# A change to a kernel

A Trainium2 kernel in Tile for eight cores. Each change is traced through the code before it is run; then its result is given, and at the end why.

## The inputs

From the reference program:

~~~python
kernel_name = 'mk_seq_preln_d1_jaxref_r8_94be7d'
_drawn_inputs = setup_float32
def setup_float32(seed: int=0):
    np.random.seed(seed)
    _w = jnp.asarray
    def _L0_attn_setup():
        import jax, jax.numpy as jnp
        import numpy as np
        D_MODEL = 128
        NUM_HEADS = 16
        DEPTH = D_MODEL // NUM_HEADS
        def _split_heads(t, B, S):
            return t.reshape(B, S, NUM_HEADS, DEPTH).transpose(0, 2, 1, 3)
        key = jax.random.key(0)
        ks = jax.random.split(key, 5)
        B, S = (2, 256)
        scale = 1.0 / np.sqrt(D_MODEL)
        return {'x': jax.random.normal(ks[0], (B, S, D_MODEL), dtype=jnp.float32), 'wq': jax.random.normal(ks[1], (D_MODEL, D_MODEL), dtype=jnp.float32) * scale, 'wk': jax.random.normal(ks[2], (D_MODEL, D_MODEL), dtype=jnp.float32) * scale, 'wv': jax.random.normal(ks[3], (D_MODEL, D_MODEL), dtype=jnp.float32) * scale, 'wo': jax.random.normal(ks[4], (D_MODEL, D_MODEL), dtype=jnp.float32) * scale, 'bo': jnp.zeros((D_MODEL,), dtype=jnp.float32)}
    _L0_attn_in = _L0_attn_setup()
    def _L0_ffn_setup():
        import jax, jax.numpy as jnp
        import numpy as np
        TOP_K = 2
        def _mlp(x, w_fc, w_proj):
            return jnp.square(jax.nn.relu(x @ w_fc.T)) @ w_proj.T
        key = jax.random.key(0)
        ks = jax.random.split(key, 6)
        B, S, D, E = (4, 256, 128, 8)
        d_ff = 4 * D
        x = jax.random.normal(ks[0], (B, S, D), dtype=jnp.float32)
        router_w = jax.random.normal(ks[1], (E, D), dtype=jnp.float32) * 0.02
        w_fc = jax.random.normal(ks[2], (E, d_ff, D), dtype=jnp.float32) * 0.02
        w_proj = jax.random.normal(ks[3], (E, D, d_ff), dtype=jnp.float32) * 0.02
        shared_fc = jax.random.normal(ks[4], (d_ff, D), dtype=jnp.float32) * 0.02
        shared_proj = jax.random.normal(ks[5], (D, d_ff), dtype=jnp.float32) * 0.02
        return {'x': x, 'router_w': router_w, 'w_fc': w_fc, 'w_proj': w_proj, 'shared_fc': shared_fc, 'shared_proj': shared_proj}
    _L0_ffn_in = _L0_ffn_setup()
    _d = {'L0_attn_x': _L0_attn_in['x'], 'L0_attn_wq': _L0_attn_in['wq'], 'L0_attn_wk': _L0_attn_in['wk'], 'L0_attn_wv': _L0_attn_in['wv'], 'L0_attn_wo': _L0_attn_in['wo'], 'L0_attn_bo': _L0_attn_in['bo'], 'L0_ffn_router_w': _L0_ffn_in['router_w'], 'L0_ffn_w_fc': _L0_ffn_in['w_fc'], 'L0_ffn_w_proj': _L0_ffn_in['w_proj'], 'L0_ffn_shared_fc': _L0_ffn_in['shared_fc'], 'L0_ffn_shared_proj': _L0_ffn_in['shared_proj']}
    _x0 = _d['L0_attn_x']
    _d['L0_attn_x'] = jax.random.normal(jax.random.fold_in(jax.random.key(0), 1), (32, 256, 128), dtype=_x0.dtype)
    del _x0
    return _d
def setup_float32(seed=0):
    import zlib
    import numpy as np
    out = dict(_drawn_inputs(seed))
    spreads = {'L0_attn_bo': (0.0, 0.1)}
    factors = {'L0_ffn_router_w': 3.234, 'L0_ffn_w_fc': 3.116, 'L0_ffn_w_proj': 2.854}
    for name, (base, spread) in spreads.items():
        noise = np.random.default_rng([zlib.crc32(name.encode()), seed]).standard_normal(out[name].shape)
        drawn = base * np.exp(spread * noise) if base else spread * noise
        out[name] = jnp.asarray(drawn.astype(out[name].dtype))
    for name, factor in factors.items():
        out[name] = (out[name] * factor).astype(out[name].dtype)
    return out
def setup_inputs():
    return {k: jnp.asarray(v).astype(jnp.bfloat16) for k, v in setup_float32(0).items()}
~~~

## The kernel

This version passes the check below.

~~~python
from concourse import bass, mybir
from concourse.libnrt import PhysicalAddress, get_dma_mask_from_physical, logical_to_physical_core_id
from concourse.masks import make_identity
BF = mybir.dt.bfloat16
F32 = mybir.dt.float32
ACTF = mybir.ActivationFunctionType
ALU = mybir.AluOpType
AX = mybir.AxisListType
NB = 4
D = 128
E = 8
SCALE = 1.0 / (8.0 ** 0.5)
def input_shard_spec():
    cores = ("core_a", "core_b", "hbm")
    return {
        "L0_attn_x": (cores, None, None),
        "L0_ffn_w_fc": (cores, None, None),
        "L0_ffn_w_proj": (cores, None, None),
    }
def _rank0_sends(tc, cc, dst, src, sem):
    for arm in tc.SwitchCoreId([mybir.EngineType.Pool], n=128):
        me = arm.logical % 8
        base = arm.logical - me
        root = _phys(base)
        if me:
            cc.remote_dma(dst[:, me], src, remote_sem=sem, pid=root.pnc, routing_id=root.rid,
                          dma_engine_mask=_mask(arm.logical, base))
        else:
            total = sum(bin(_mask(base + r, base)).count("1") for r in range(1, 8))
            cc.wait_entry_barrier(synchronizes=[dst[:]])
            cc.wait_inc(sem, total, acquire=[dst[:]])
def _phys(logical):
    return PhysicalAddress.from_phys(logical_to_physical_core_id(logical))
def _mask(src, dst):
    return get_dma_mask_from_physical(logical_to_physical_core_id(src), logical_to_physical_core_id(dst))
def kernel(tc, ins, outs):
    nc = tc.nc
    x, out = ins["L0_attn_x"], outs[0]
    with (
        tc.sbuf_pool(name="const", bufs=1) as cp,
        tc.sbuf_pool(name="work", bufs=2) as wp,
        tc.sbuf_pool(name="hid", bufs=4) as hp,
        tc.psum_pool(name="big", bufs=3) as pb,
        tc.psum_pool(name="acc", bufs=1) as pa,
        tc.tile_pool(name="dram", bufs=2, space=bass.MemoryType.DRAM) as dp,
    ):
        nc.scalar.preload_act_table_set("natural_log_exp_and_others")
        x_sb = cp.tile([128, NB, 2, D], BF, name="x_sb")
        wts = {}
        for n in ("wq", "wk", "wv", "wo"):
            wts[n] = cp.tile([D, D], BF, name=n)
        bo_b = cp.tile([128, D], BF, name="bo_b")
        rw = cp.tile([E, D], BF, name="rw")
        fc_nat = cp.tile([128, 2, 4, D], BF, name="fc_nat")
        pj_nat = cp.tile([128, 2, 512], BF, name="pj_nat")
        def ldw(eng, n):
            eng.dma_start(out=wts[n][:], in_=ins["L0_attn_" + n][:, :])
        nc.sync.dma_start(out=x_sb[:, 0], in_=x[0].rearrange("(p t) d -> p t d", t=2))
        ldw(nc.scalar, "wk")
        ldw(nc.sync, "wq")
        ldw(nc.scalar, "wv")
        ident = cp.tile([128, 128], BF, name="ident")
        make_identity(nc, ident[:])
        for b in range(1, NB):
            nc.sync.dma_start(out=x_sb[:, b], in_=x[b].rearrange("(p t) d -> p t d", t=2))
        nc.scalar.dma_start(out=fc_nat[:, 0], in_=ins["L0_ffn_w_fc"][0].rearrange("(p c) d -> p c d", c=4))
        nc.scalar.dma_start(out=pj_nat[:, 0], in_=ins["L0_ffn_w_proj"][0])
        nc.sync.dma_start(out=bo_b[:], in_=ins["L0_attn_bo"][None, :].to_broadcast([128, D]))
        ldw(nc.sync, "wo")
        nc.sync.dma_start(out=rw[:], in_=ins["L0_ffn_router_w"][:, :])
        nc.sync.dma_start(out=fc_nat[:, 1], in_=ins["L0_ffn_shared_fc"].rearrange("(p c) d -> p c d", c=4))
        nc.sync.dma_start(out=pj_nat[:, 1], in_=ins["L0_ffn_shared_proj"][:, :])
        eps = cp.tile([128, 1], F32, name="eps")
        nc.gpsimd.memset(eps[:], 1e-5)
        wqp = cp.tile([128, 2, 2, 128], BF, name="wqp")
        wkp = cp.tile([128, 2, 128], BF, name="wkp")
        nc.gpsimd.memset(wqp[:], 0.0)
        nc.gpsimd.memset(wkp[:], 0.0)
        wq4 = wts["wq"][:].rearrange("p (T g j d) -> p T g j d", T=2, g=4, j=2)
        wk4 = wts["wk"][:].rearrange("p (T gj d) -> p T gj d", T=2, d=8)
        wqp4 = wqp[:].rearrange("p T j (g jj d) -> p T j g jj d", g=4, jj=2)
        kbi = cp.tile([128, 1], F32, name="kbi")
        def consts():
            for j in range(2):
                nc.vector.tensor_copy(out=wqp4[:, :, j, :, j, 0:8], in_=wq4[:, :, :, j, :])
            nc.vector.tensor_copy(out=wkp[:].rearrange("p T (gj d) -> p T gj d", d=16)[:, :, :, 0:8], in_=wk4)
            nc.vector.reduce_sum(out=kbi[:], in_=ident[:].rearrange("p (a c) -> p a c", c=16)[:, :, 8], axis=AX.X)
        vm = cp.tile([128, NB, 2, 16, 9], BF, name="vm")
        nc.gpsimd.memset(vm[:, :, :, :, 8:9], 1.0)
        xb = cp.tile([128, NB, 2, D], F32, name="xb")
        rwT = cp.tile([D, E], BF, name="rwT")
        xnT = cp.tile([128, NB, 2, 128], BF, name="xnT")
        kT = cp.tile([128, 2, NB * 256], BF, name="kT")
        qT = cp.tile([128, 2, 2, NB * 256], BF, name="qT")
        wmine = cp.tile([128, 2, 1024], BF, name="wmine")
        wall = cp.tile([128, 8, 1024], BF, name="wall")
        def fcT(e, c):
            return (wmine[:, 1] if e == E else wall[:, e])[:, c * 128:(c + 1) * 128]
        def pjT(e, c):
            return (wmine[:, 1] if e == E else wall[:, e])[:, 512 + c * 128:512 + (c + 1) * 128]
        every = [cp.tile([128, 8, 2 * D], BF, name=f"every{b}") for b in range(NB)]
        def layernorm(src, dst, nt, tag):
            st = wp.tile([128, nt, 6], F32, tag=tag + "st", name="st")
            mv = wp.tile([128, nt, 2], F32, tag=tag + "mv", name="mv")
            for t in range(nt):
                nc.vector.bn_stats(out=st[:, t], in_=src[:, t])
                nc.vector.bn_aggr(out=mv[:, t], in_=st[:, t])
            rs = wp.tile([128, nt], F32, tag=tag + "rs", name="rs")
            nc.scalar.activation(out=rs[:], in_=mv[:, :, 1], func=ACTF.Ln, bias=eps[:])
            nc.scalar.activation(out=rs[:], in_=rs[:], func=ACTF.Exp, scale=-0.5)
            for t in range(nt):
                nc.vector.tensor_scalar(out=dst[:, t], in0=src[:, t], scalar1=mv[:, t, 0:1], scalar2=rs[:, t:t + 1],
                                        op0=ALU.subtract, op1=ALU.mult)
        xns = {}
        banks = ["m", "yp"]
        def bank_tile(name):
            banks.append(banks.pop(0))
            return pa.tile([128, 512], F32, tag=banks[-1], name=name)
        def pro_ln(b):
            xns[b] = wp.tile([128, 2, D], BF, tag="xn", name="xn", bufs=4)
            layernorm(x_sb[:, b], xns[b], 2, "l1")
        def pro_t(b0, n):
            pp = bank_tile("pp")
            tpv = pp[:].bitcast(BF)
            for b in range(b0, b0 + n):
                for t in range(2):
                    c = 2 * (b - b0) + t
                    nc.tensor.transpose(tpv[:, c * 128:(c + 1) * 128], xns[b][:, t], ident[:])
            nc.vector.tensor_copy(out=xnT[:, b0:b0 + n].rearrange("p b t n -> p (b t n)"), in_=tpv[:, 0:256 * n])
        def pro_k(b):
            xT = xnT[:, b].rearrange("p t n -> p (t n)")
            kp = bank_tile("kp")[:].rearrange("p (T n) -> p T n", T=2)
            for T in range(2):
                nc.tensor.matmul(kp[:, T], lhsT=wkp[:, T], rhs=xT, start=True, stop=True)
            nc.vector.tensor_scalar(out=kT[:, :, 256 * b:256 * b + 256], in0=kp, scalar1=kbi[:], scalar2=None, op0=ALU.add)
        def pro_q(b):
            xT = xnT[:, b].rearrange("p t n -> p (t n)")
            qp = pb.tile([128, 2, 2, 256], F32, tag="big", name="qp")
            for T in range(2):
                for j in range(2):
                    nc.tensor.matmul(qp[:, T, j], lhsT=wqp[:, T, j], rhs=xT, start=True, stop=True)
                act = nc.vector.tensor_copy if (T and b) else nc.scalar.copy
                act(out=qT[:, T, :, 256 * b:256 * b + 256], in_=qp[:, T])
        def pro_v(b):
            xT = xnT[:, b].rearrange("p t n -> p (t n)")
            vp = bank_tile("vp")
            for t in range(2):
                nc.tensor.matmul(vp[:, t * 128:(t + 1) * 128], lhsT=xT[:, t * 128:(t + 1) * 128], rhs=wts["wv"][:], start=True, stop=True)
            nc.vector.tensor_copy(out=vm[:, b, :, :, 0:8], in_=vp[:, 0:256].rearrange("p (t h d) -> p t h d", t=2, d=8))
        def weights(e):
            pv = pj_nat[:, e].rearrange("p (f c) -> p c f", c=4)
            for half in range(2):
                tpv = bank_tile("tpw")[:].bitcast(BF)
                for c in range(4):
                    nc.tensor.transpose(tpv[:, c * 128:(c + 1) * 128], pv[:, c] if half else fc_nat[:, e, c], ident[:])
                nc.vector.tensor_copy(out=wmine[:, e, half * 512:half * 512 + 512], in_=tpv[:, 0:512])
        def router_w():
            rpv = bank_tile("rps")[:].bitcast(BF)
            nc.tensor.transpose(rpv[:, 0:E], rw[:], ident[0:E, 0:E])
            nc.vector.tensor_copy(out=rwT[:], in_=rpv[:, 0:E])
        P_tiles = {}
        def att_scores(b, i):
            T, kt = i // 2, i % 2
            if i == 0:
                P_tiles[b] = wp.tile([128, 2, 16, 256], BF, tag="P", name="P", bufs=3)
            sps = [pb.tile([128, 2, 2, 256], F32, tag="big", name="sp") for _ in range(2)]
            for gp in range(2):
                for gg in range(2):
                    g = 2 * gp + gg
                    r = slice(32 * g, 32 * g + 32)
                    nc.tensor.matmul(sps[gp][:, gg], lhsT=kT[r, T, b * 256 + kt * 128:b * 256 + kt * 128 + 128],
                                     rhs=qT[r, T, :, b * 256:(b + 1) * 256], start=True, stop=True, tile_position=(32 * g, 0))
            for gp in range(2):
                h0 = 8 * T + 4 * gp
                nc.scalar.activation(out=P_tiles[b][:, kt, h0:h0 + 4].rearrange("p h q -> p (h q)"),
                                     in_=sps[gp][:].rearrange("p g j q -> p (g j q)"), func=ACTF.Exp, scale=SCALE)
        x1s = {}
        def att_out(b):
            P = P_tiles[b]
            bt = "yp" if b == 0 else "m"
            nd = pa.tile([128, 2, 16, 9], F32, tag=bt, name="nd")
            for h in range(16):
                for t in range(2):
                    for kt in range(2):
                        nc.tensor.matmul(nd[:, t, h], lhsT=P[:, kt, h, t * 128:(t + 1) * 128], rhs=vm[:, b, kt, h],
                                         start=(kt == 0), stop=(kt == 1))
            rec = wp.tile([128, 2, 16, 1], F32, tag="rec", name="rec")
            nc.vector.reciprocal(out=rec[:], in_=nd[:, :, :, 8:9])
            ctx = wp.tile([128, 2, 16, 8], BF, tag="ctx", name="ctx")
            nc.vector.tensor_mul(out=ctx[:], in0=nd[:, :, :, 0:8], in1=rec[:].to_broadcast([128, 2, 16, 8]))
            cps = pa.tile([128, 512], F32, tag=bt, name="cps")
            cpv = cps[:].bitcast(BF)
            for t in range(2):
                nc.tensor.transpose(cpv[:, t * 128:(t + 1) * 128], ctx[:, t].rearrange("p h d -> p (h d)"), ident[:])
            cT = wp.tile([128, 256], BF, tag="cT", name="cT")
            nc.vector.tensor_copy(out=cT[:], in_=cpv[:, 0:256])
            op = pa.tile([128, 512], F32, tag=bt, name="op")
            for t in range(2):
                nc.tensor.matmul(op[:, t * 128:(t + 1) * 128], lhsT=cT[:, t * 128:(t + 1) * 128], rhs=wts["wo"][:], start=True, stop=True)
            x1 = wp.tile([128, 2, D], F32, tag="x1", name="x1", bufs=3)
            nc.vector.tensor_add(out=x1[:], in0=op[:, 0:256].rearrange("p (t d) -> p t d", t=2), in1=xb[:, b])
            x1s[b] = x1
        ffn_in = {}
        x2s = {}
        def ffn_prep(b):
            bt = "yp" if b == 0 else "m"
            x1 = x1s[b]
            xn = wp.tile([128, 2, D], BF, tag="xn2", name="xn2")
            layernorm(x1, xn, 2, "l2")
            tp = pa.tile([128, 512], F32, tag=bt, name="tp2")
            tpv = tp[:].bitcast(BF)
            for t in range(2):
                nc.tensor.transpose(tpv[:, t * 128:(t + 1) * 128], xn[:, t], ident[:])
            x2T = wp.tile([128, 2, 128], BF, tag="x2T", name="x2T")
            nc.vector.tensor_copy(out=x2T[:], in_=tpv[:, 0:256].rearrange("p (t n) -> p t n", t=2))
            lp = pa.tile([128, 512], F32, tag=bt, name="lp")
            lg = lp[:, 0:16].rearrange("p (t e) -> p t e", t=2)
            for t in range(2):
                nc.tensor.matmul(lg[:, t], lhsT=x2T[:, t], rhs=rwT[:], start=True, stop=True)
            m8 = wp.tile([128, 2, E], F32, tag="m8", name="m8")
            for t in range(2):
                nc.vector.max(out=m8[:, t], in_=lg[:, t])
            dl = wp.tile([128, 2, E], F32, tag="dl", name="dl")
            nc.vector.tensor_sub(out=dl[:], in0=lg, in1=m8[:, :, 0:1].to_broadcast([128, 2, E]))
            mk = wp.tile([128, 2, E], F32, tag="mk", name="mk")
            nc.vector.tensor_tensor(out=mk[:], in0=lg, in1=m8[:, :, 1:2].to_broadcast([128, 2, E]), op=ALU.is_ge)
            ex = wp.tile([128, 2, 2, E], F32, tag="ex", name="ex")
            nc.scalar.activation(out=ex[:, 0], in_=dl[:], func=ACTF.Exp)
            eh = wp.tile([128, 2, E], F32, tag="eh", name="eh")
            nc.scalar.activation(out=eh[:], in_=dl[:], func=ACTF.Exp, scale=0.5)
            nc.vector.tensor_mul(out=ex[:, 1], in0=mk[:], in1=ex[:, 0])
            zs = wp.tile([128, 2, 2], F32, tag="zs", name="zs")
            nc.vector.reduce_sum(out=zs[:], in_=ex[:], axis=AX.X)
            dn = wp.tile([128, 2], F32, tag="dn", name="dn")
            nc.vector.scalar_tensor_tensor(out=dn[:], in0=zs[:, 0], scalar=1e-9, in1=zs[:, 1], op0=ALU.mult, op1=ALU.max)
            nc.scalar.activation(out=dn[:], in_=dn[:], func=ACTF.Ln)
            nc.scalar.activation(out=dn[:], in_=dn[:], func=ACTF.Exp, scale=-0.5)
            nc.vector.tensor_mul(out=mk[:], in0=eh[:], in1=mk[:])
            sq = wp.tile([128, 2, E], BF, tag="sq", name="sq")
            nc.vector.tensor_mul(out=sq[:], in0=mk[:], in1=dn[:].unsqueeze(2).to_broadcast([128, 2, E]))
            xsT = wp.tile([128, 2, E, 128], BF, tag="xsT", name="xsT")
            if b == 0:
                for t in range(2):
                    bp = pb.tile([128, E, 128], F32, tag="big", name="bp")
                    for e in range(E):
                        nc.tensor.matmul(bp[:, e], lhsT=sq[:, t, e:e + 1].to_broadcast([128, 128]), rhs=ident[:], start=True, stop=True)
                    nc.vector.tensor_mul(out=xsT[:, t], in0=x2T[:, t:t + 1].to_broadcast([128, E, 128]), in1=bp[:])
            else:
                sp = pa.tile([128, 512], F32, tag=bt, name="sqp")
                spv = sp[:].bitcast(BF)
                nc.tensor.transpose(spv[0:16, 0:128], sq[:].rearrange("p t e -> p (t e)"), ident[:])
                sqT = wp.tile([16, 128], BF, tag="sqT", name="sqT")
                nc.vector.tensor_copy(out=sqT[:], in_=spv[0:16, 0:128])
                sqd = dp.tile([16, 128], BF, tag="sqd", name="sqd")
                nc.sync.dma_start(out=sqd[:], in_=sqT[:])
                bc = wp.tile([128, 2, E, 128], BF, tag="bc", name="bc")
                nc.sync.dma_start(out=bc[:].rearrange("p t e n -> p (t e n)"),
                                  in_=sqd[:].rearrange("r n -> (r n)").unsqueeze(0).to_broadcast([128, 2048]))
                for t in range(2):
                    nc.vector.tensor_mul(out=xsT[:, t], in0=x2T[:, t:t + 1].to_broadcast([128, E, 128]), in1=bc[:, t])
            x2s[b] = x2T
            yp = pa.tile([128, 2, D], F32, tag="yp", name="yp")
            ffn_in[b] = (xsT, yp)
        def ffn_expert(b, i, e):
            xsT, yp = ffn_in[b]
            hps = pb.tile([128, 4, 256], F32, tag="big", name="hps")
            for c in range(4):
                nc.tensor.matmul(hps[:, c], lhsT=fcT(e, c), rhs=(x2s[b][:] if e == E else xsT[:, :, e]), start=True, stop=True)
            hr = hp.tile([128, 4, 256], BF, tag="hr", name="hr")
            hs = hp.tile([128, 4, 256], BF, tag="hs", name="hs")
            if i % 3 != 1:
                nc.scalar.activation(out=hr[:], in_=hps[:], func=ACTF.Relu)
            else:
                nc.vector.tensor_scalar_max(out=hr[:], in0=hps[:], scalar1=0.0)
            if i % 3 == 1:
                nc.gpsimd.tensor_mul(out=hs[:], in0=hr[:], in1=hr[:])
            else:
                nc.vector.tensor_mul(out=hs[:], in0=hr[:], in1=hr[:])
            hss[b, i] = hs
        hss = {}
        def ffn_y(b, i, e):
            yp = ffn_in[b][1]
            hs = hss[b, i]
            for c in range(4):
                for t in range(2):
                    nc.tensor.matmul(yp[:, t], lhsT=hs[:, c, t * 128:(t + 1) * 128], rhs=pjT(e, c),
                                     start=(i == 0 and c == 0 and t == 0), stop=(i == E and c == 3),
                                     skip_group_check=True)
        yo = cp.tile([128, NB, 2, D], BF, name="yo")
        def ffn_out(b):
            xsT, yp = ffn_in[b]
            nc.vector.tensor_add(out=yo[:, b], in0=yp[:], in1=x1s[b][:])
        order = [E] + list(range(E))
        def sends(b):
            _rank0_sends(tc, cc, every[b], yo[:, b].rearrange("p t d -> p (t d)"), cc.sems[b])
            nc.vector.tensor_copy(out=every[b][:, 0], in_=yo[:, b].rearrange("p t d -> p (t d)"))
            ov = out[:, :, :].rearrange("(r b) (p t) d -> b p r (t d)", r=8, t=2)
            (nc.sync if b % 2 else nc.scalar).dma_start(out=ov[b], in_=every[b][:])
        warm = cp.tile([128, 512], BF, name="warm")
        nc.vector.memset(warm[:], 0.0)
        wps = pa.tile([128, 512], F32, tag="m", name="wps")
        for _ in range(10):
            nc.tensor.matmul(wps[:], lhsT=warm[:, 0:128], rhs=warm[:], start=True, stop=True)
        def send_weights():
            with tc.collective(replica_groups=[list(range(8))], shared_outs=[wall[:]], sems=1) as cw:
                inc = cw.remote_dma_broadcast_einops(wall[:], wmine[:, 0], remote_sem=cw.sems[0], repeat="R p f -> S p R f")
                cw.wait_inc(cw.sems[0], inc, acquire=[wall[:]])
        def early(b):
            for t in range(2):
                nc.gpsimd.tensor_add(out=xb[:, b, t], in0=x_sb[:, b, t], in1=bo_b[:])
        with tc.manual_schedule(engines={mybir.EngineType.DVE}):
            pro_ln(0)
            consts()
            pro_t(0, 1)
            pro_k(0)
            pro_q(0)
            att_scores(0, 0)
            pro_ln(1)
        early(0)
        weights(0)
        send_weights()
        att_scores(0, 1)
        pro_ln(2)
        pro_ln(3)
        pro_t(1, 3)
        pro_k(1)
        pro_q(1)
        att_scores(0, 2)
        att_scores(0, 3)
        pro_v(0)
        router_w()
        banks.remove("yp")
        att_out(0)
        ffn_prep(0)
        pro_k(2)
        pro_q(2)
        pro_v(1)
        pro_k(3)
        pro_q(3)
        weights(1)
        pro_v(2)
        pro_v(3)
        for b in range(1, NB):
            early(b)
        for b in range(NB):
            nc.gpsimd.memset(every[b][:], 0.0)
        ev = []
        for b in range(NB):
            if b:
                ev.append((4 * (b + 1) - 0.5, "B", b, 0))
            for i in range(4):
                if b:
                    ev.append((4 * b + i, "A", b, i))
            for i in range(9):
                p = 9 + (9 * b + i) / 3
                ev.append((p, "C", b, i))
                ev.append((p + 0.7, "Y", b, i))
            ev.append((p + 0.8, "O", b, 0))
        ev.sort()
        with tc.collective(replica_groups=[list(range(8))], shared_outs=[every[b][:] for b in range(NB)], sems=NB) as cc:
            for _, k, b, i in ev:
                if k == "A":
                    att_scores(b, i)
                elif k == "B":
                    att_out(b)
                    ffn_prep(b)
                elif k == "C":
                    ffn_expert(b, i, order[i])
                elif k == "Y":
                    ffn_y(b, i, order[i])
                elif k == "O":
                    ffn_out(b)
                    sends(b)
~~~

## The check

Each version is built for the chip and then run in the instruction-level simulator with its race detector on. The run must end, and the outputs must be finite and agree with the reference within bounds. A version can fail by a data race, a semaphore race, a deadlock, NaN or inf, wrong values, a read of memory that it has not written, or a refusal by the build. The simulator fills memory that was never written with NaN and refuses most reads of bytes that still belong to an earlier tile. Tile gives a tile its slot at its first write; tiles of one tag take their slots in the order in which the code first writes them, while other ready work may be reordered; a deadlock over slots is found when the kernel is built.

## Change 1, to the kernel above

~~~diff
--- before.py
+++ after.py
@@ -133,14 +133,16 @@
             for T in range(2):
                 nc.tensor.matmul(kp[:, T], lhsT=wkp[:, T], rhs=xT, start=True, stop=True)
             nc.vector.tensor_scalar(out=kT[:, :, 256 * b:256 * b + 256], in0=kp, scalar1=kbi[:], scalar2=None, op0=ALU.add)
-        def pro_q(b):
+        def pro_q(b, one_bank=False):
             xT = xnT[:, b].rearrange("p t n -> p (t n)")
-            qp = pb.tile([128, 2, 2, 256], F32, tag="big", name="qp")
+            if not one_bank:
+                qp = pb.tile([128, 2, 2, 256], F32, tag="big", name="qp")
             for T in range(2):
+                qt = bank_tile("qp1")[:].rearrange("p (j n) -> p j n", j=2) if one_bank else qp[:, T]
                 for j in range(2):
-                    nc.tensor.matmul(qp[:, T, j], lhsT=wqp[:, T, j], rhs=xT, start=True, stop=True)
+                    nc.tensor.matmul(qt[:, j], lhsT=wqp[:, T, j], rhs=xT, start=True, stop=True)
                 act = nc.vector.tensor_copy if (T and b) else nc.scalar.copy
-                act(out=qT[:, T, :, 256 * b:256 * b + 256], in_=qp[:, T])
+                act(out=qT[:, T, :, 256 * b:256 * b + 256], in_=qt)
         def pro_v(b):
             xT = xnT[:, b].rearrange("p t n -> p (t n)")
             vp = bank_tile("vp")
@@ -238,6 +240,12 @@
             nc.vector.tensor_mul(out=mk[:], in0=eh[:], in1=mk[:])
             sq = wp.tile([128, 2, E], BF, tag="sq", name="sq")
             nc.vector.tensor_mul(out=sq[:], in0=mk[:], in1=dn[:].unsqueeze(2).to_broadcast([128, 2, E]))
+            sqs[b] = sq
+            x2s[b] = x2T
+        sqs = {}
+        def ffn_scale(b):
+            bt = "yp" if b == 0 else "m"
+            sq, x2T = sqs[b], x2s[b]
             xsT = wp.tile([128, 2, E, 128], BF, tag="xsT", name="xsT")
             if b == 0:
                 for t in range(2):
@@ -258,7 +266,6 @@
                                   in_=sqd[:].rearrange("r n -> (r n)").unsqueeze(0).to_broadcast([128, 2048]))
                 for t in range(2):
                     nc.vector.tensor_mul(out=xsT[:, t], in0=x2T[:, t:t + 1].to_broadcast([128, E, 128]), in1=bc[:, t])
-            x2s[b] = x2T
             yp = pa.tile([128, 2, D], F32, tag="yp", name="yp")
             ffn_in[b] = (xsT, yp)
         def ffn_expert(b, i, e):
@@ -319,55 +326,66 @@
         early(0)
         weights(0)
         send_weights()
-        att_scores(0, 1)
-        pro_ln(2)
-        pro_ln(3)
-        pro_t(1, 3)
-        pro_k(1)
-        pro_q(1)
-        att_scores(0, 2)
-        att_scores(0, 3)
-        pro_v(0)
-        router_w()
-        banks.remove("yp")
-        att_out(0)
-        ffn_prep(0)
-        pro_k(2)
-        pro_q(2)
-        pro_v(1)
-        pro_k(3)
-        pro_q(3)
-        weights(1)
-        pro_v(2)
-        pro_v(3)
+        ev = []
+        def at(when, fn, *args):
+            ev.append((when, len(ev), fn, args))
+        def expert(b, i):
+            ffn_expert(b, i, order[i])
+        def project(b, i):
+            ffn_y(b, i, order[i])
+        def one_bank_only():
+            banks.remove("yp")
+        def finish(b):
+            ffn_out(b)
+            sends(b)
+        def clear(b):
+            early(b)
+            nc.gpsimd.memset(every[b][:], 0.0)
+        A0 = 17.0
+        for b in range(NB):
+            for i in range(4):
+                if b < 3:
+                    at(A0 + 7.4 * b + 1.85 * i, att_scores, b, i) if b or i else None
+                else:
+                    at(40.5 + 2.6 * i, att_scores, b, i)
+        at(17.1, pro_t, 1, 1)
+        at(17.2, pro_k, 1)
+        at(17.3, pro_q, 1, True)
+        at(20.0, pro_v, 0)
+        at(20.1, router_w)
+        at(20.2, pro_ln, 2)
+        at(20.3, pro_ln, 3)
+        at(21.0, pro_t, 2, 2)
+        at(22.0, pro_k, 2)
+        at(24.0, one_bank_only)
+        at(24.1, att_out, 0)
+        at(24.2, pro_q, 2)
+        at(26.0, pro_k, 3)
+        at(28.5, pro_q, 3)
+        at(28.6, pro_v, 1)
+        at(28.7, ffn_prep, 0)
+        at(29.0, weights, 1)
+        at(30.0, pro_v, 2)
+        at(30.1, pro_v, 3)
         for b in range(1, NB):
-            early(b)
-        for b in range(NB):
-            nc.gpsimd.memset(every[b][:], 0.0)
-        ev = []
-        for b in range(NB):
-            if b:
-                ev.append((4 * (b + 1) - 0.5, "B", b, 0))
-            for i in range(4):
-                if b:
-                    ev.append((4 * b + i, "A", b, i))
+            at(24.3, clear, b)
+        at(24.4, nc.gpsimd.memset, every[0][:], 0.0)
+        at(32.0, att_out, 1)
+        at(33.0, ffn_prep, 1)
+        at(35.5, ffn_scale, 0)
+        at(36.0, ffn_scale, 1)
+        at(41.0, att_out, 2)
+        at(42.0, ffn_prep, 2)
+        at(49.0, ffn_scale, 2)
+        at(50.5, att_out, 3)
+        at(51.0, ffn_prep, 3)
+        at(55.0, ffn_scale, 3)
+        for b, (t0, dt) in enumerate(((37, 1.35), (49.2, 1.15), (59.6, 1.1), (69.6, 1.1))):
             for i in range(9):
-                p = 9 + (9 * b + i) / 3
-                ev.append((p, "C", b, i))
-                ev.append((p + 0.7, "Y", b, i))
-            ev.append((p + 0.8, "O", b, 0))
-        ev.sort()
+                at(t0 + dt * i, expert, b, i)
+                at(t0 + dt * i + 2.2, project, b, i)
+            at(t0 + dt * 8 + 2.3, finish, b)
+        ev.sort(key=lambda v: v[:2])
         with tc.collective(replica_groups=[list(range(8))], shared_outs=[every[b][:] for b in range(NB)], sems=NB) as cc:
-            for _, k, b, i in ev:
-                if k == "A":
-                    att_scores(b, i)
-                elif k == "B":
-                    att_out(b)
-                    ffn_prep(b)
-                elif k == "C":
-                    ffn_expert(b, i, order[i])
-                elif k == "Y":
-                    ffn_y(b, i, order[i])
-                elif k == "O":
-                    ffn_out(b)
-                    sends(b)
+            for _, _, fn, args in ev:
+                fn(*args)
~~~

### Trace

1. The diff, hunk by hunk.
 - `pro_q` gains `one_bank`: two one-bank tiles from `bank_tile("qp1")` (tags "m"/"yp") replace one two-bank "big" tile.
 - `ffn_prep` is cut after `sq`; `sqs[b]` and `x2s[b]` carry the results, and the new `ffn_scale` holds `xsT`, `sqp`, `sqd`, `bc` and the `yp` tile.
 - The straight prologue and the old event list become one sorted list. Score, projection, expert and send calls get new times.
 - `early(1..3)` and the four memsets of `every[b]` become events, so they now run inside `with tc.collective(... shared_outs=[every[b][:] ...], sems=NB) as cc`.

2. Is `qt` legal? `bank_tile("qp1")[:].rearrange("p (j n) -> p j n", j=2)` is [128,2,256] F32, which is 2048 bytes or one bank. The matmuls write 256 columns each. For b=1, T=0 is drained by `nc.scalar.copy` and T=1 by `nc.vector.tensor_copy`, into a [128,2,256] slice of `qT`. Two start=True matmuls share the bank; the second clears bits but not data, as the Trainium skill's PSUM page states, and neither group accumulates further. Closed.

3. Are scores fed in time?
 - b=1: `pro_t` 17.1, `pro_k` 17.2, `pro_q` 17.3; first score 17+7.4=24.4.
 - b=2: layernorm 20.2, transpose 21, `pro_k` 22, `pro_q` 24.2; first score 31.8.
 - b=3: `pro_ln` 20.3, `pro_k` 26, `pro_q` 28.5; first score 40.5.
 - b=0: `... if b or i else None` skips only (0,0), already called; the others are at 18.85, 20.7 and 22.55.
 Every slice of `kT` and `qT` has an earlier writer in the code.

4. `att_out` reads `P`, `vm` and `xb`.
 - b=0 at 24.1: last score 22.55, `pro_v(0)` 20.0, `early(0)` called before the list.
 - b=1 at 32: last score 29.95, `pro_v` 28.6, `clear(1)` 24.3.
 - b=2 at 41: last score 37.35, `pro_v` 30.0.
 - b=3 at 50.5: last score 48.3, `pro_v` 30.1.
 `P` has three slots; P(3) at 40.5 takes the one that `att_out(0)` gave up. `x1` has three; x1(3) at 50.5 follows `finish(0)` at 37+10.8+2.3=50.1. No read precedes its writer.

5. Could tag "yp" deadlock? After 24.0 `banks` holds only "m". `att_out(0)` and `ffn_prep(0)` use "yp" and finish with it by 28.7. The FFN accumulators are first written by `project(b,0)` at 39.2, 51.4, 61.8 and 71.8. Their predecessors end with `finish` at 50.1, 60.7 and 70.7. The tile() calls in `ffn_scale` come earlier (b=1 at 36), but a slot is given at the first write. Tag "m" is opened and drained inside single calls, one after another. Neither tag crosses.

6. Could `xsT`, with two slots, deadlock? xsT(2) at 49.0 follows `expert(0,8)` at 47.8. xsT(3) is first written at 55.0, while `expert(1,8)`, the last reader of xsT(1), stands at 49.2+9.2=58.4. So the multiply of `ffn_scale(3)` must wait for readers later in the code. Do those readers need that multiply? `expert(1,6..8)` needs a "big" slot, xsT(1), `wall` and `hr`/`hs` slots, none of which hangs on xsT(3). Other ready work may be reordered past a write that lacks a slot, so this delays but makes no cycle.

7. `hs` has four slots. With lag 2.2 and spacing 1.35, 1.15 or 1.1, two or three tiles are open (the 1.1 case ties at 2.2). That fits. `x2T`: tile 2 at 42 follows `expert(0,0)` at 37; tile 3 at 51 follows `expert(1,0)` at 49.2. `sq` tile 3 at 51 follows `ffn_scale(1)` at 36. `sqs` is bound before any call. `weights(1)` at 29.0 precedes `expert(0,0)` at 37, which reads `wmine[:, 1]`. All of these close.

8. The moved memsets. Before the change, `nc.gpsimd.memset(every[b][:], 0.0)` stood ahead of the `with`, so opening the collective came after the local writes to its `shared_outs`. Now `clear(1..3)` at 24.3 and the memset of `every[0]` at 24.4 run after it opens. Who else writes those bytes? On cores 1 to 7, `cc.remote_dma(dst[:, me], src, remote_sem=sem, ...)` writes slice `me` of `every[b]` on rank 0.

9. What orders rank 0's memset before a peer's write? The engines and cores run apart and are joined only through semaphores, so a chain from rank 0's Pool to the peer's DMA is needed. The candidates are these.
 - The collective's entry handshake: peers wait for ready signals. Raised at the opening, it cannot cover a memset traced afterwards.
 - `cc.wait_entry_barrier(synchronizes=[dst[:]])`: it stands in rank 0's arm at `sends(b)`, after the memset, and is a wait by rank 0. It sends nothing visible to the peers.
 - `cc.wait_inc(sem, total, acquire=[dst[:]])`: it orders rank 0's later reads after the arrivals, not the arrivals after the memset.
 - The weight broadcast `send_weights()` precedes the memsets, so its semaphore proves nothing about them.
 The distance from 24.3 to 50.1 is only position in the local list; a peer may run ahead.

10. Does the old `tensor_copy(out=every[b][:, 0], ...)` show that local writes inside the collective are harmless? It touches slice 0 only, after the acquire, and no peer writes slice 0. The memset covers slices 1 to 7 as well, so it overlaps all seven incoming writes.

11. The lines that raise the ready signal are not printed. Were it held back until the first remote operation on `every[b]`, the memset would be covered. Nothing printed shows that; the printed form names `shared_outs` at the opening.

12. Weighing. Slots, banks, shapes and first writes close. The one access without a visible ordering line is the Pool memset of `every[b]` against the remote writes into rank 0, certain in the code though harmless in most timings. The forecast is a data race on `every`, with doubt because the signal's place is unseen.

Verdict before the run: it fails with a data race (chance of passing: 45 in 100).

### Result

The version failed with a data race.

~~~text
concourse.bass_interp.WorkerRaceCondition: Worker process crashed during simulation: 1 (exit code 1)
Worker 1 raised bass_rust.RaceCondition: Multi-core race on every0_156: prior op issued by core 0, current op issued by core 1 (detected on core 0)
WRITE(every0_156) without proper synchronization with prior op WRITE(every0_156) which is core 0 Pool instruction #23, but this WRITE is only synchronized with core 0 Pool instructions through #10.
Prior Instruction I-435 :  PL Memset out=[dt.bfloat16@every0_156_set:[[2048, 128], [1, 2048]]] mode=Const constant=0  update:S[Pool_88]++1 layer=timed_kernel
Current Instruction I-1058 :  PL RemoteDMAHostgenTriggerAnt wait:S[monotonic_255]>=R[Pool_monotonic_255_cnt] out=[dt.bfloat16@every0_156_set+256:[[2048, 128], [1, 256]]] in=[dt.bfloat16@yo_160_set:[[1024, 128], [1, 256]]] local_sem_update=SyncUpdate(sync_type='semaphore', id=121, ant_name='DMAHOSTGEN3_88', update_mode='sem-add-imm', update_value=16, update_reg=None) dma_engine_masks=[65535] alu_ops=[0] n_srcs=[1] n_dsts=[1] dst_core_ids=[4] dst_routing_ids=[0] dst_write_sems=[102] dst_write_sem_names=['collective_1_88'] src_core_ids=[256] src_read_sems=[256] src_read_sem_names=['']  layer=time [cut]
Prior Instruction Traceback:
File "kernel.py", line 391, in kernel
fn(*args)
Current Instruction Traceback:
File "kernel.py", line 391, in kernel
fn(*args)
File "kernel.py", line 340, in finish
sends(b)
File "kernel.py", line 302, in sends
_rank0_sends(tc, cc, every[b], yo[:, b].rearrange("p t d -> p (t d)"), cc.sems[b])
File "kernel.py", line 26, in _rank0_sends
cc.remote_dma(dst[:, me], src, 
~~~

## Trying a fix

Step 9 found this fault: Pool #23, the `Memset` of `every0_156` on core 0 (I-435), runs past the opening, while core 1's `RemoteDMAHostgenTriggerAnt` (I-1058), writing at +256, is ordered only through Pool #10. The memsets must be traced before the `with`.

~~~diff
--- before.py
+++ after.py
@@ -341,5 +341,4 @@
         def clear(b):
             early(b)
-            nc.gpsimd.memset(every[b][:], 0.0)
         A0 = 17.0
         for b in range(NB):
@@ -370,5 +369,6 @@
         for b in range(1, NB):
             at(24.3, clear, b)
-        at(24.4, nc.gpsimd.memset, every[0][:], 0.0)
+        for b in range(NB):
+            nc.gpsimd.memset(every[b][:], 0.0)
         at(32.0, att_out, 1)
         at(33.0, ffn_prep, 1)
~~~

The direct loop traces all four memsets before the collective opens, as in the passing kernel, so its entry signal can cover every slice; `clear` keeps only `early`. No tile or slot is added, since `every0` to `every3` are separate constants. The failing version reached simulation, so its slots built. What remains is that the earlier memsets alter the schedule, or that a second race hid behind this one; both seem unlikely. Chance of passing: 88 in 100.

The patched version passed the check.

The run confirms that tracing the four memsets ahead of the `with` cures the race; the version was not run on a chip. "Must" in the cause is too strong: a later signal that rank 0 raises after the memsets, and that the peers' sends wait for, would also do. That the entry signal is what now covers the memsets is inferred, since the lines that raise it are not printed. It gives up only the memsets' place as events at 24.3 and 24.4. The hunk in `clear` and the direct loop together mend `every[1]` to `every[3]`, but no run tested that alone.

## Why change 1 failed

The deciding rule comes from the race report: a peer's remote write is ordered only behind the Pool work that the synchronization it received covers, and a later Pool write needs an order of its own. Before the change the memsets stood ahead of `with tc.collective(...)`, so the entry (likely the source of that order) covered them.

No line or message has the memset landing after a peer's data.

The trace in hindsight. Steps 8 and 9 decided it, and they hold. The recounted times hold: `finish(0)` 50.1, `finish(1)` 60.7, `finish(2)` 70.7, last score of b=2 37.35, last reader of `xsT(1)` 58.4.

Step 9's remarks on the entry handshake and the entry barrier, and step 11, rested on lines not printed. The result settles step 11's doubt for `every[0]`: the signal was not held back far enough to cover its memset. Step 12's "harmless in most timings" is a guess; no run timed it. The patched version clears the slot and tag doubts of steps 5 to 7, since it keeps those lines. The trace named no second fault, and the run showed none.

To carry over. When local writes to a collective's `shared_outs` buffers move from before its opening to inside it, check what orders each of them before the peers' remote writes to the same bytes; a `wait_inc` with `acquire=` orders this core's later accesses after the arrivals, not the arrivals after its earlier writes.
